# Rebalancing the expert outputs between the scatter path and the one-hot product path, with a second slot for weighed rows

A Trainium2 kernel in raw Bass, reviewed for correctness before it was run.

## The reference

~~~python
import numpy as np
import jax
import jax.numpy as jnp
def _softmax(x, axis=-1):
    return jax.nn.softmax(x, axis=axis)
def _gelu(x):
    return jax.nn.gelu(x, approximate=True)
def _silu(x):
    return jax.nn.silu(x)
def _sigmoid(x):
    return jax.nn.sigmoid(x)
def _layernorm(x, axis=-1, eps=1e-05):
    m = jnp.mean(x, axis=axis, keepdims=True)
    v = jnp.var(x, axis=axis, keepdims=True)
    return (x - m) / jnp.sqrt(v + eps)
def _scatter_add(tgt, idx, src, axis=0):
    return tgt.at[idx].add(src)
def _segment_sum(src, seg, n):
    return jax.ops.segment_sum(src, seg, n)
kernel_name = 'mk_adaln_d1_jaxref_r8_e43f67'
def setup_inputs(seed: int=0):
    np.random.seed(seed)
    _w = jnp.asarray
    def _L0_attn_setup():
        import jax, jax.numpy as jnp
        import numpy as np
        EPS = 1e-06
        N_HEADS = 16
        def _heads(t, B, N, H, Dk):
            return t.reshape(B, N, H, Dk).transpose(0, 2, 1, 3)
        key = jax.random.key(seed)
        ks = jax.random.split(key, 5)
        B, N, D = (64, 64, 128)
        x = jax.random.normal(ks[0], (B, N, D), dtype=jnp.float32)
        s = 0.02
        W_q = jax.random.normal(ks[1], (D, D), dtype=jnp.float32) * s
        W_k = jax.random.normal(ks[2], (D, D), dtype=jnp.float32) * s
        W_v = jax.random.normal(ks[3], (D, D), dtype=jnp.float32) * s
        W_o = jax.random.normal(ks[4], (D, D), dtype=jnp.float32) * s
        z = jnp.zeros((D,), dtype=jnp.float32)
        return {'x': x, 'W_q': W_q, 'b_q': z, 'W_k': W_k, 'b_k': z, 'W_v': W_v, 'b_v': z, 'W_o': W_o, 'b_o': z}
    _L0_attn_in = _L0_attn_setup()
    def _L0_ffn_setup():
        import jax, jax.numpy as jnp
        import numpy as np
        B, S, D = (4, 512, 128)
        E, F_EXP = (16, 256)
        F_C = 2.0
        F_SH = 256
        key = jax.random.key(seed)
        ks = jax.random.split(key, 8)
        s = 0.02
        return {'hidden_states': jax.random.normal(ks[0], (B, S, D), jnp.float32), 'gate_w': jax.random.normal(ks[1], (E, D), jnp.float32) * s, 'Wg': jax.random.normal(ks[2], (E, F_EXP, D), jnp.float32) * s, 'Wu': jax.random.normal(ks[3], (E, F_EXP, D), jnp.float32) * s, 'Wd': jax.random.normal(ks[4], (E, D, F_EXP), jnp.float32) * s, 'Ws_g': jax.random.normal(ks[5], (F_SH, D), jnp.float32) * s, 'Ws_u': jax.random.normal(ks[6], (F_SH, D), jnp.float32) * s, 'Ws_d': jax.random.normal(ks[7], (D, F_SH), jnp.float32) * s}
    _L0_ffn_in = _L0_ffn_setup()
    _L0_c = _w((lambda *s: np.random.randn(*s).astype(np.float32) * 0.05)(2, 128))
    _L0_wmod = _w((lambda *s: np.random.randn(*s).astype(np.float32) * 0.05)(128, 6 * 128) * 128 ** (-0.5))
    _d = {'L0_attn_x': _L0_attn_in['x'], 'L0_attn_W_q': _L0_attn_in['W_q'], 'L0_attn_b_q': _L0_attn_in['b_q'], 'L0_attn_W_k': _L0_attn_in['W_k'], 'L0_attn_b_k': _L0_attn_in['b_k'], 'L0_attn_W_v': _L0_attn_in['W_v'], 'L0_attn_b_v': _L0_attn_in['b_v'], 'L0_attn_W_o': _L0_attn_in['W_o'], 'L0_attn_b_o': _L0_attn_in['b_o'], 'L0_ffn_gate_w': _L0_ffn_in['gate_w'], 'L0_ffn_Wg': _L0_ffn_in['Wg'], 'L0_ffn_Wu': _L0_ffn_in['Wu'], 'L0_ffn_Wd': _L0_ffn_in['Wd'], 'L0_ffn_Ws_g': _L0_ffn_in['Ws_g'], 'L0_ffn_Ws_u': _L0_ffn_in['Ws_u'], 'L0_ffn_Ws_d': _L0_ffn_in['Ws_d'], 'L0_c': _L0_c, 'L0_wmod': _L0_wmod}
    _x0 = _d['L0_attn_x']
    _d['L0_attn_x'] = jax.random.normal(jax.random.fold_in(jax.random.key(seed), 1), (2, 1024, 128), dtype=_x0.dtype)
    del _x0
    return _d
def reference(L0_attn_x, L0_attn_W_q, L0_attn_b_q, L0_attn_W_k, L0_attn_b_k, L0_attn_W_v, L0_attn_b_v, L0_attn_W_o, L0_attn_b_o, L0_ffn_gate_w, L0_ffn_Wg, L0_ffn_Wu, L0_ffn_Wd, L0_ffn_Ws_g, L0_ffn_Ws_u, L0_ffn_Ws_d, L0_c, L0_wmod):
    def _L0_attn_ref(x, W_q, b_q, W_k, b_k, W_v, b_v, W_o, b_o):
        import jax, jax.numpy as jnp
        import numpy as np
        EPS = 1e-06
        N_HEADS = 16
        def _heads(t, B, N, H, Dk):
            return t.reshape(B, N, H, Dk).transpose(0, 2, 1, 3)
        B, N, Dm = x.shape
        H = N_HEADS
        Dk = Dm // H
        q = _heads(x @ W_q.T + b_q, B, N, H, Dk)
        k = _heads(x @ W_k.T + b_k, B, N, H, Dk)
        v = _heads(x @ W_v.T + b_v, B, N, H, Dk)
        dec = jnp.exp(-jnp.arange(N, dtype=jnp.float32) / N)[None, None, :, None]
        qf = jax.nn.relu(q) * dec
        kf = jax.nn.relu(k) * dec
        KV = jnp.einsum('bhnd,bhne->bhde', kf, v)
        Ksum = kf.sum(axis=2)
        denom = jnp.einsum('bhnd,bhd->bhn', qf, Ksum) + EPS
        out = jnp.einsum('bhnd,bhde->bhne', qf, KV) / denom[..., None]
        out = out.transpose(0, 2, 1, 3).reshape(B, N, Dm)
        return out @ W_o.T + b_o
    def _L0_ffn_ref(hidden_states, gate_w, Wg, Wu, Wd, Ws_g, Ws_u, Ws_d):
        import jax, jax.numpy as jnp
        import numpy as np
        B, S, D = (4, 512, 128)
        E, F_EXP = (16, 256)
        F_C = 2.0
        F_SH = 256
        b, s, d = hidden_states.shape
        e = gate_w.shape[0]
        cap = int(s * F_C / e)
        logits = jnp.einsum('bsd,ed->bse', hidden_states, gate_w)
        scores = jax.nn.softmax(logits, axis=-1).transpose(0, 2, 1)
        topk_w, topk_idx = jax.lax.top_k(scores, cap)
        x_tok = jnp.take_along_axis(hidden_states[:, None, :, :], topk_idx[..., None], axis=2)
        g = jnp.einsum('becd,efd->becf', x_tok, Wg)
        u = jnp.einsum('becd,efd->becf', x_tok, Wu)
        h = jax.nn.gelu(g, approximate=False) * u
        eo = jnp.einsum('becf,edf->becd', h, Wd) * topk_w[..., None]
        offs = (jnp.arange(b) * s)[:, None, None]
        flat_idx = (topk_idx + offs).reshape(-1)
        flat = jnp.zeros((b * s, d), hidden_states.dtype)
        flat = flat.at[flat_idx].add(eo.reshape(-1, d))
        out = flat.reshape(b, s, d)
        gs = jnp.einsum('bsd,fd->bsf', hidden_states, Ws_g)
        us = jnp.einsum('bsd,fd->bsf', hidden_states, Ws_u)
        shared = jnp.einsum('bsf,df->bsd', jax.nn.gelu(gs, approximate=False) * us, Ws_d)
        return out + shared
    x = L0_attn_x
    mod = (_silu(L0_c) @ L0_wmod).reshape(L0_c.shape[0], 6, 1, -1)
    sa, ca, ga, sb, cb, gb = (mod[:, 0], mod[:, 1], mod[:, 2], mod[:, 3], mod[:, 4], mod[:, 5])
    ga = (2 * (ga >= 0) - 1) * jnp.maximum(jnp.abs(ga), 0.25)
    gb = (2 * (gb >= 0) - 1) * jnp.maximum(jnp.abs(gb), 0.25)
    h = _layernorm(x, axis=-1) * (1 + ca) + sa
    x = x + ga * _L0_attn_ref(h, L0_attn_W_q, L0_attn_b_q, L0_attn_W_k, L0_attn_b_k, L0_attn_W_v, L0_attn_b_v, L0_attn_W_o, L0_attn_b_o)
    h = _layernorm(x, axis=-1) * (1 + cb) + sb
    x = x + gb * _L0_ffn_ref(h, L0_ffn_gate_w, L0_ffn_Wg, L0_ffn_Wu, L0_ffn_Wd, L0_ffn_Ws_g, L0_ffn_Ws_u, L0_ffn_Ws_d)
    return x
_drawn_inputs = setup_inputs
def setup_inputs(seed=0):
    import zlib
    import numpy as np
    out = dict(_drawn_inputs(seed))
    spreads = {'L0_attn_b_q': (0.0, 0.8),
     'L0_attn_b_k': (0.0, 0.8),
     'L0_attn_b_v': (0.0, 0.8),
     'L0_attn_b_o': (0.0, 0.306)}
    factors = {'L0_attn_W_q': 8.0,
     'L0_attn_W_k': 8.0,
     'L0_attn_W_v': 8.0,
     'L0_attn_W_o': 8.0,
     'L0_ffn_gate_w': 8.0,
     'L0_ffn_Wg': 8.0,
     'L0_ffn_Wu': 8.0,
     'L0_ffn_Wd': 8.0,
     'L0_ffn_Ws_g': 8.0,
     'L0_ffn_Ws_u': 8.0,
     'L0_ffn_Ws_d': 8.0}
    for name, (base, spread) in spreads.items():
        noise = np.random.default_rng([zlib.crc32(name.encode()), seed]).standard_normal(out[name].shape)
        drawn = base * np.exp(spread * noise) if base else spread * noise
        out[name] = jnp.asarray(drawn.astype(out[name].dtype))
    for name, factor in factors.items():
        out[name] = (out[name] * factor).astype(out[name].dtype)
    return out
~~~

## The kernel before

This version passed the check below.

Parts that the change does not touch are left out, as marked.

~~~python
from contextlib import ExitStack
import concourse.bass as bass
from concourse import mybir
P = 128
B, N, D = 2, 1024, 128
H = 16
E, F = 16, 256
CAP = 2 * N // E
FT = F // P
TILES = B * N // P
TPB = N // P
GT = 4
GROUPS = TILES // GT
GPB = GROUPS // B
GN = GT * P
HALF = N // 2
QUARTERS = HALF // P
ROUNDS = CAP // 8
ROWS = 2 * B * E
UNITS = 2 * B
WCOLS = 3 * FT * P
PAIRS = E // 2
WSLOTS = 4
XSLOTS = 2 * UNITS
AHEAD = 6
LN_EPS = 1e-5
F32 = mybir.dt.float32
F32R = mybir.dt.float32r
U32 = mybir.dt.uint32
ALU = mybir.AluOpType
ACT = mybir.ActivationFunctionType
AX_X = mybir.AxisListType.X
EARLY = {"c": (0, B), "bq": (B, B + 1), "eps": (B + 1, B + 2), "wmod": (B + 2, B + 2 + 6 * D)}
ATTN = {"wq": (0, 128), "wk": (128, 256), "wv": (256, 384), "wo": (384, 512), "bv": (512, 640),
        "bo": (640, 768), "gate": (768, 784)}
CONST = {"ident": (0, 128), "flip": (128, 256), "blocks": (256, 384), "heads": (384, 400),
         "dec": (400, 408), "epsdec": (408, 416)}
MOD_SA, MOD_CA, MOD_GA, MOD_SB, MOD_CB, MOD_GB = range(6)
def adaln_moe_block(nc, x, early, attn, bk_row, const, iota, wexp, out):
    xhat_rows = [nc.dram_tensor(f"xhat_rows{b}", [N, D], F32, kind="Internal").ap() for b in range(B)]
    base_rows = [nc.dram_tensor(f"base_rows{b}", [N, D], F32, kind="Internal").ap() for b in range(B)]
# ... lines 42 to 44 left out
    with ctx:
        def sb(name, shape, dt=F32):
            return ctx.enter_context(nc.sbuf_tensor(name, shape, dt))
        def sem(name):
            return ctx.enter_context(nc.semaphore(name))
# ... lines 50 to 75 left out
        gb_diag = sb("gb_diag", [P, B, P])
        gb_row = sb("gb_row", [P, B, D])
        wo_gated = sb("wo_gated", [P, B, D])
        bo_gated = sb("bo_gated", [P, B, D])
# ... lines 80 to 104 left out
        where = sb("where", [ROWS, CAP], U32)
        wheref = sb("wheref", [ROWS, CAP])
        lists = sb("lists", [P, 2, 2, B * E])
        first_wins = sb("first_wins", [P, B * E])
        second_place = sb("second_place", [P, B * E])
        place_gap = sb("place_gap", [P, B * E])
        place_add = sb("place_add", [P, B * E])
        chosen_w = sb("chosen_w", [P, E, B])
        chosen_at = sb("chosen_at", [P, E, B])
        chosen_row = sb("chosen_row", [P, E, B], U32)
        gelu_s = sb("gelu_s", [P, 2, FT, GN])
        up_s = sb("up_s", [P, 2, FT, GN])
        hid_s = sb("hid_s", [P, 2, FT, GN])
        xe = sb("xe", [P, XSLOTS, D])
        xeT = sb("xeT", [P, UNITS, P])
        gelu_e = sb("gelu_e", [P, UNITS, FT, P])
        hid_e = sb("hid_e", [P, UNITS, FT, P])
        weighed = sb("weighed", [P, B, D])
        back = sb("back", [P, B, N], F32R)
        eo_full = sb("eo_full", [P, B, D])
        eo_hi = sb("eo_hi", [P, B, D], F32R)
        eo_lo = sb("eo_lo", [P, B, D], F32R)
        base_sb = sb("base_sb", [P, TILES, D])
        moeT = sb("moeT", [P, GROUPS, GN])
        y_sb = sb("y_sb", [P, TILES, D])
        def col(t, table, name):
            a, b = table[name]
            return t[:, a:b]
        def group(t, g):
            return t[:, g * GT:(g + 1) * GT, :]
        def tiled(p, width=P):
            return p.rearrange("p (t q) -> p t q", q=width)
        ident, flip = col(const_sb, CONST, "ident"), col(const_sb, CONST, "flip")
        blocks, heads = col(const_sb, CONST, "blocks"), col(const_sb, CONST, "heads")
        dec, epsdec = col(const_sb, CONST, "dec"), col(const_sb, CONST, "epsdec")
        eps_col = col(early_sb, EARLY, "eps")
        wmod_at = EARLY["wmod"][0]
        def modulation(j, b):
            return mod[:, j * B + b:j * B + b + 1]
        def gate_col(which, b):
            return gates[:, which, b:b + 1]
        psum = ctx.enter_context(nc.psum_tensor("psum", [P, 8 * GN], F32))
        def banks(i, n=1):
            return psum[:, i * GN:(i + n) * GN]
        q_ps, k_ps, v_ps = banks(0), banks(1), banks(2)
        kv_ps = (banks(3), banks(0))
# ... lines 151 to 157 left out
        def norm_ps(n):
            return t_ps[n % 2] if n < GROUPS else route_ps[n - GROUPS]
        acc = (banks(0), banks(3), banks(5), banks(4))
        room = (banks(1), banks(2), banks(6), banks(7))
        hid_ps = room
        merge_ps = room[3]
        gu_ps, xeT_ps, eo_ps = room[0:2], room[2], room[3]
        x_in = [sem(f"x_in{g}") for g in range(GROUPS)]
        early_in, attn_in, const_in, bk_in = sem("early_in"), sem("attn_in"), sem("const_in"), sem("bk_in")
# ... lines 167 to 170 left out
        rows_in = [sem(f"rows_in{n}") for n in range(XSLOTS)]
        scattered = [sem(f"scattered{b}") for b in range(B)]
        base_in = [sem(f"base_in{b}") for b in range(B)]
        y_out = sem("y_out")
# ... lines 175 to 190 left out
        logit_mm = sem("logit_mm")
        top_done, shift_done, expd_done = sem("top_done"), sem("shift_done"), sem("expd_done")
        total_done, rtotal_done, score_done = sem("total_done"), sem("rtotal_done"), sem("score_done")
        scoresT_mm = sem("scoresT_mm")
        max_done, place_done, strike_done, wheref_done = (sem("max_done"), sem("place_done"), sem("strike_done"),
                                                          sem("wheref_done"))
        lists_mm, merge_steps, flip_mm = sem("lists_mm"), sem("merge_steps"), sem("flip_mm")
        sg_mm, su_mm = sem("sg_mm"), sem("su_mm")
        sgelu_done, sup_done, shid_done, sdown_mm = sem("sgelu_done"), sem("sup_done"), sem("shid_done"), sem("sdown_mm")
        xeT_mm, xeT_done, gu_mm = sem("xeT_mm"), sem("xeT_done"), sem("gu_mm")
        gelu_done, hid_done, eo_mm = sem("gelu_done"), sem("hid_done"), sem("eo_mm")
        weighed_done, lo_done = sem("weighed_done"), sem("lo_done")
        hi_done, back_done, back_mm = sem("hi_done"), sem("back_done"), sem("back_mm")
        moe_act, moe_dve, moeT_mm, y_done = sem("moe_act"), sem("moe_dve"), sem("moeT_mm"), sem("y_done")
        MOD_COPIED, MOD_SCALES = 1, 3
        LISTED, MERGED = 1, 8
        BE = B * E
        def second(u):
            return u // B == 1
        def number(p):
            k, odd = p
            return k * 2 + odd
        def before(p):
            k, odd = p
            return (k, 0) if odd else (k - 1, 1)
        def after(p):
            k, odd = p
            return (k + 1, 0) if odd else (k, 1)
        def x_slot(p, u):
            return p[1] * UNITS + u
        def w_slot(p, u):
            return p[1] * 2 + u // B
        FIRST, LAST = (0, 0), (PAIRS // 2 - 1, 1)
        def same(p, q):
            return isinstance(p[0], int) and p == q
        def all_steps(engine, step):
            for u in range(UNITS):
                step(FIRST, u)
            step(after(FIRST), 0)
            with engine.Fori(0, PAIRS // 2 - 1) as k:
                for u in range(1, UNITS):
                    step((k, 1), u)
                for u in range(UNITS):
                    step((k + 1, 0), u)
                step((k + 1, 1), 0)
            for u in range(1, UNITS):
                step(LAST, u)
        block = ctx.enter_context(nc.Block())
        @block.sync
        def _(sp):
            sp.dma_start(group(x_sb, 0), group(x_v, 0)).then_inc(x_in[0], 16)
            sp.dma_start(early_sb[:, :], early).then_inc(early_in, 16)
            sp.dma_start(group(x_sb, 1), group(x_v, 1)).then_inc(x_in[1], 16)
            sp.dma_start(const_sb[:, :], const).then_inc(const_in, 16)
            sp.dma_start(attn_sb[:, :], attn).then_inc(attn_in, 16)
            sp.dma_start(bk_sb[:, :], bk_row).then_inc(bk_in, 16)
            for g in range(2, GROUPS):
                sp.dma_start(group(x_sb, g), group(x_v, g)).then_inc(x_in[g], 16)
            sp.dma_start(wshared[:, :], wexp[E, :, :]).then_inc(shared_in, 16)
            sp.dma_start(iota_sb[:, :], iota).then_inc(iota_in, 16)
            for n in range(WSLOTS):
                sp.dma_start(wring[:, n, :], wexp[n, :, :]).then_inc(w_in[n], 16)
            for g in range(GROUPS):
                rows = slice((g % GPB) * GN, (g % GPB + 1) * GN)
                sp.wait_ge(x1_done, g + 1)
                sp.dma_start(base_rows[g // GPB][rows, :].rearrange("(t p) d -> p t d", p=P), group(xg, g)).then_inc(base_out, 16)
                sp.wait_ge(xhat_dve, (GROUPS + g + 1) * GT // 2)
                sp.wait_ge(xhat_pool, (GROUPS + g + 1) * GT // 2)
                sp.dma_start(xhat_rows[g // GPB][rows, :].rearrange("(t p) d -> p t d", p=P), group(xhat, g)).then_inc(rows_out, 16)
            with sp.Fori(1, PAIRS // 2) as k:
                for n in range(WSLOTS):
                    sp.wait_ge(eo_mm, (k - 1) * 2 * UNITS + B * (n + 1))
                    sp.dma_start(wring[:, n, :], wexp[bass.ds(k * WSLOTS + n, 1), :, :].rearrange("a p n -> p (a n)")).then_inc(w_in[n], 16)
            for b in range(B):
                sp.wait_ge(scattered[b], 16 * (PAIRS))
                sp.dma_start(base_sb[:, b * TPB:(b + 1) * TPB, :], base_rows[b].rearrange("(t p) d -> p t d", p=P))\
                    .then_inc(base_in[b], 16)
            for g in range(GROUPS):
                sp.wait_ge(y_done, g + 1)
                sp.dma_start(group(out_v, g), group(y_sb, g)).then_inc(y_out, 16)
            sp.wait_ge(y_out, 16 * GROUPS)
        @block.gpsimd
        def _(pool):
            def normalise(n, src):
                g = n % GROUPS
                pool.wait_ge(rstd_done, 2 * n + 2)
                if n >= GROUPS:
                    pool.wait_ge(xT_mm, g + 1)
                for t in range(GT // 2):
                    m = n * GT + t
                    pool.tensor_scalar(xhat[:, g * GT + t, :], src[:, g * GT + t, :], minus_mean[:, m:m + 1], rstd[:, m:m + 1],
                                       op0=ALU.add, op1=ALU.mult).then_inc(xhat_pool, 1)
            for n in range(GROUPS):
                normalise(n, x_sb)
            pool.wait_ge(gated_done, 2)
            for g in range(GROUPS):
                pool.tensor_tensor(group(xg, g), group(x_sb, g),
                                   bo_gated[:, g // GPB:g // GPB + 1, :].to_broadcast([P, GT, D]),
                                   op=ALU.add).then_inc(xg_done, 1)
            pool.wait_ge(gate_steps, 4)
            for b in range(B):
                pool.tensor_scalar(gb_diag[:, b, :], ident, gate_col(1, b), 0.0, op0=ALU.mult, op1=ALU.add).then_inc(gbdiag_done, 1)
            for n in range(GROUPS, 2 * GROUPS):
                normalise(n, xg)
            for c in range(GROUPS):
                for f in range(FT):
                    n = c * FT + f + 1
                    pool.wait_ge(sgelu_done, n)
                    pool.wait_ge(sup_done, n)
                    if c >= 2:
                        pool.wait_ge(sdown_mm, c - 1)
                    pool.tensor_tensor(hid_s[:, c % 2, f, :], gelu_s[:, c % 2, f, :], up_s[:, c % 2, f, :],
                                       op=ALU.mult).then_inc(shid_done, 1)
            def expert_batch(n):
                return n // B, n % B
            def gather(n):
                e, b = expert_batch(n)
                if n >= XSLOTS:
                    pool.wait_ge(xeT_mm, n - XSLOTS + 1)
                pool.indirect_dma_start(
                    out=xe[:, n % XSLOTS, :], out_offset=None, in_=xhat_rows[b],
                    in_offset=bass.IndirectOffsetOnAxis(ap=chosen_row[:, e, b:b + 1], axis=0)).then_inc(rows_in[n % XSLOTS], 16)
            def scatter(n):
                e, b = expert_batch(n)
                if n >= UNITS:
                    pool.wait_ge(scattered[b], 16 * (n // UNITS))
                pool.wait_ge(weighed_done, n // UNITS * B + b + 1)
                pool.indirect_dma_start(
                    out=base_rows[b], out_offset=bass.IndirectOffsetOnAxis(ap=chosen_row[:, e, b:b + 1], axis=0),
                    in_=weighed[:, b, :], in_offset=None, compute_op=ALU.add).then_inc(scattered[b], 16)
            pool.wait_ge(rows_out, 16 * GROUPS)
            pool.wait_ge(base_out, 16 * GROUPS)
            pool.wait_ge(merge_steps, MERGED)
            for n in range(-AHEAD, B * E):
                if n + AHEAD < B * E:
                    gather(n + AHEAD)
                if n >= 1 and not second((n - 1) % UNITS):
                    scatter(n - 1)
        @block.scalar
        def _(act):
            act.wait_ge(early_in, 16)
            act.activation(exp_c[:, :], col(early_sb, EARLY, "c"), ACT.Exp, scale=-1.0).then_inc(exp_c_done, 1)
            def norm_std(n):
                act.wait_ge(moments_done, (n + 1) * GT)
                act.activation(std[:, n * GT:(n + 1) * GT], moments[:, n * GT:(n + 1) * GT, 1], ACT.Sqrt,
                               bias=eps_col).then_inc(std_done, 1)
            def modulated(n, scale, shift):
                g = n % GROUPS
                act.wait_ge(xT_mm, n + 1)
                act.activation(group(hT, g), tiled(norm_ps(n)), ACT.Identity, scale=scale[:, g // GPB:g // GPB + 1],
                               bias=modulation(shift, g // GPB)).then_inc(hT_done, 1)
            def modulated_a(g):
                if g == 0:
                    act.wait_ge(mod_steps, MOD_SCALES)
                modulated(g, scale_a, MOD_SA)
# ... lines 346 to 383 left out
            for b in range(B):
                act.wait_ge(shift_done, (b + 1) * GPB)
                at = slice(b * TPB, (b + 1) * TPB)
                act.activation(expd[:, at, :], shifted[:, at, :], ACT.Exp).then_inc(expd_done, 1)
            act.wait_ge(gb_mm, 1)
            act.activation(gb_row[:, :, :], tiled(gb_ps[:, 0:B * D]), ACT.Copy).then_inc(gbrow_done, 1)
            for c in range(GROUPS):
                for f in range(FT):
                    n = c * FT + f + 1
                    act.wait_ge(sg_mm, n)
                    if c >= 2:
                        act.wait_ge(shid_done, n - 2 * FT)
                    act.activation(gelu_s[:, c % 2, f, :], hid_ps[f], ACT.Gelu).then_inc(sgelu_done, 1)
                    act.wait_ge(su_mm, n)
                    act.activation(up_s[:, c % 2, f, :], hid_ps[FT + f], ACT.Copy).then_inc(sup_done, 1)
            def evacuate_x(p, u):
                b = u % B
                act.wait_ge(xeT_mm, number(p) * UNITS + u + 1)
                act.activation(xeT[:, u, :], xeT_ps[:, u * P:(u + 1) * P], ACT.Identity,
                               scale=scale_b[:, b:b + 1], bias=modulation(MOD_SB, b)).then_inc(xeT_done, 1)
            def gelu(p, u):
                act.wait_ge(gu_mm, number(p) * UNITS + u + 1)
                act.activation(gelu_e[:, u, :, :], tiled(gu_ps[u % 2][:, 0:F]), ACT.Gelu).then_inc(gelu_done, 1)
            def high_part(p, u):
                b = u % B
                act.wait_ge(eo_mm, number(p) * UNITS + u + 1)
                if not same(p, FIRST):
                    act.wait_ge(back_mm, number(before(p)) * B + b + 1)
                act.activation(eo_hi[:, b, :], eo_ps[:, 0:D], ACT.Copy,
                               scale=chosen_w[:, bass.ds(number(p) * 2 + 1, 1), b]).then_inc(hi_done, 1)
                act.activation(eo_full[:, b, :], eo_ps[:, 0:D], ACT.Copy,
                               scale=chosen_w[:, bass.ds(number(p) * 2 + 1, 1), b]).then_inc(hi_done, 1)
            def step(p, u):
                if u + 1 < UNITS:
                    evacuate_x(p, u + 1)
                elif not same(p, LAST):
                    evacuate_x(after(p), 0)
                gelu(p, u)
                if u == 3:
                    high_part(p, 2)
                elif u == 0 and not same(p, FIRST):
                    high_part(before(p), 3)
            def gate_moe(g):
                act.wait_ge(back_mm, B * (PAIRS - 1) + g // GPB + 1)
                act.activation(moeT[:, g, :], acc[g], ACT.Copy, scale=gate_col(1, g // GPB)).then_inc(moe_act, 1)
            act.wait_ge(merge_steps, MERGED)
            evacuate_x(FIRST, 0)
            all_steps(act, step)
            high_part(LAST, UNITS - 1)
            for g in range(GROUPS - 1):
                gate_moe(g)
        @block.vector
        def _(dve):
            dve.memset(ones[:, :], 1.0).then_inc(ones_set, 1)
            dve.wait_ge(ones_set, 1)
            dve.tensor_copy(ones_two[:, :], ones[0:2, 0:P]).then_inc(ones_set, 1)
            def norm_stats(n, src):
                g = n % GROUPS
                for t in range(GT):
                    dve.bn_stats(stats[:, n * GT + t, :], src[:, g * GT + t, :]).then_inc(stats_done, 1)
                for t in range(GT):
                    dve.wait_ge(stats_done, n * GT + t + 1)
                    dve.bn_aggr(moments[:, n * GT + t, :], stats[:, n * GT + t, :]).then_inc(moments_done, 1)
            def normalise(n, src):
# ... lines 448 to 456 left out
                for t in range(GT // 2, GT):
                    m = n * GT + t
                    dve.tensor_scalar(xhat[:, g * GT + t, :], src[:, g * GT + t, :], minus_mean[:, m:m + 1], rstd[:, m:m + 1],
                                      op0=ALU.add, op1=ALU.mult).then_inc(xhat_dve, 1)
            dve.wait_ge(x_in[0], 16)
            norm_stats(0, x_sb)
# ... lines 463 to 482 left out
            dve.scalar_tensor_tensor(bk_parts[:, :], bk_sb[:, 0:D], bk_sb[:, D + 1:D + 2], bk_rest[:, :],
                                     op0=ALU.mult, op1=ALU.add).then_inc(bk_steps, 1)
            dve.wait_ge(x_in[2], 16)
            norm_stats(2, x_sb)
# ... lines 487 to 492 left out
            dve.wait_ge(gate_steps, 3)
            dve.scalar_tensor_tensor(gates[:, :, :], gate_sign[:, :, :], -1.0, gate_size[:, :, :], op0=ALU.add, op1=ALU.mult)\
                .then_inc(gate_steps, 1)
            dve.wait_ge(gate_steps, 4)
# ... lines 497 to 509 left out
            def heads_of(b):
                dve.wait_ge(kv_mm, (b + 1) * GPB)
                dve.tensor_copy(ksum[:, b:b + 1], kv_ps[b][:, D:D + 1]).then_inc(ksum_done, 1)
                dve.wait_ge(ksum_done, b + 1)
                dve.scalar_tensor_tensor(kv_full[:, b, :], col(attn_sb, ATTN, "bv"), ksum[:, b:b + 1],
                                         kv_ps[b][:, 0:D], op0=ALU.mult, op1=ALU.add).then_inc(kvfull_done, 1)
                dve.tensor_scalar_mul(kv_heads[:, b, D:D + H], heads, ksum[:, b:b + 1]).then_inc(kv_done, 1)
                dve.wait_ge(kvfull_done, b + 1)
                dve.tensor_tensor(kv_heads[:, b, 0:D], kv_full[:, b, :], blocks, op=ALU.mult).then_inc(kv_done, 1)
            for g in range(GROUPS):
                if g >= 2:
                    dve.wait_ge(kv_mm, g - 1)
                dec_g = dec[:, (g % GPB) * GT:(g % GPB + 1) * GT].unsqueeze(2)
                dve.tensor_copy(v_sb[:, g % 2, :, D:D + 1], dec_g).then_inc(v_done, 1)
                dve.wait_ge(v_mm, g + 1)
                dve.tensor_tensor(v_sb[:, g % 2, :, 0:D], tiled(v_ps), dec_g.to_broadcast([P, GT, D]),
                                  op=ALU.mult).then_inc(v_done, 1)
                if g == GPB:
                    heads_of(0)
            def divide(g):
                s = g % 2
                dve.wait_ge(o_mm, g + 1)
                if g >= 2:
                    dve.wait_ge(attT_mm, g - 1)
                eps_g = epsdec[:, (g % GPB) * GT:(g % GPB + 1) * GT]
                o = tiled(o_ps[s], 256)
                dve.tensor_tensor(den[:, s, :, :], o[:, :, D:D + H], eps_g.unsqueeze(2).to_broadcast([P, GT, H]),
                                  op=ALU.add).then_inc(den_done, 1)
                dve.wait_ge(den_done, g + 1)
                dve.reciprocal(rden[:, s, :, :], den[:, s, :, :]).then_inc(rden_done, 1)
# ... lines 540 to 544 left out
            def residual(g):
                dve.wait_ge(y_mm, g + 1)
                dve.wait_ge(xg_done, g + 1)
                dve.tensor_tensor(group(xg, g), group(xg, g), tiled(y_ps[g % 2]), op=ALU.add).then_inc(x1_done, 1)
                dve.wait_ge(x1_done, g + 1)
            def soften_in(g):
# ... lines 551 to 557 left out
            def soften_out():
                for b in range(B):
                    at = slice(b * TPB, (b + 1) * TPB)
                    dve.wait_ge(expd_done, b + 1)
                    dve.tensor_reduce(total[:, at], expd[:, at, :], axis=AX_X, op=ALU.add).then_inc(total_done, 1)
                dve.wait_ge(total_done, B)
                dve.reciprocal(rtotal[:, :], total[:, :]).then_inc(rtotal_done, 1)
# ... lines 565 to 573 left out
            for g in range(GROUPS):
                residual(g)
                norm_stats(GROUPS + g, xg)
                if g < GPB:
                    divide(g + 2)
                    normalise(GROUPS + g, xg)
# ... lines 580 to 587 left out
            for r in range(ROUNDS):
                at = slice(8 * r, 8 * r + 8)
                now, then = work[:, r % 2, :] if r else scoresT_ps[0:ROWS, :], work[:, (r + 1) % 2, :]
                if r:
                    dve.wait_ge(strike_done, r)
# ... lines 593 to 605 left out
            flipped = merge_ps[:, 4 * BE:6 * BE].rearrange("p (k r) -> p k r", k=2)
            def by_batch(a):
                return a.rearrange("p (b e) -> p b e", b=B)
            dve.tensor_scalar_add(second_place[:, :], flipped[:, 1, :], float(HALF)).then_inc(merge_steps, 1)
            dve.tensor_tensor(first_wins[:, :], lists[:, 0, 0, :], flipped[:, 0, :], op=ALU.is_ge).then_inc(merge_steps, 1)
            dve.wait_ge(merge_steps, LISTED + 1)
            dve.tensor_tensor(place_gap[:, :], lists[:, 1, 0, :], second_place[:, :], op=ALU.subtract).then_inc(merge_steps, 1)
            dve.tensor_tensor(chosen_w[:, :, :].rearrange("p e b -> p b e"), by_batch(lists[:, 0, 0, :]),
                              by_batch(flipped[:, 0, :]), op=ALU.max).then_inc(merge_steps, 1)
            dve.wait_ge(merge_steps, LISTED + 3)
            dve.tensor_tensor(place_add[:, :], place_gap[:, :], first_wins[:, :], op=ALU.mult).then_inc(merge_steps, 1)
            dve.wait_ge(merge_steps, LISTED + 5)
            for chosen in (chosen_row, chosen_at):
                dve.tensor_tensor(chosen[:, :, :].rearrange("p e b -> p b e"), by_batch(second_place[:, :]),
                                  by_batch(place_add[:, :]), op=ALU.add).then_inc(merge_steps, 1)
            def way_back(p, b):
                if not same(p, FIRST):
                    dve.wait_ge(back_mm, number(before(p)) * B + b + 1)
                dve.tensor_scalar(back[:, b, :], iota_sb[:, :], chosen_at[:, bass.ds(number(p) * 2 + 1, 1), b], None,
                                  op0=ALU.is_equal).then_inc(back_done, 1)
            def hidden(p, u):
                dve.wait_ge(gelu_done, number(p) * UNITS + u + 1)
                dve.tensor_tensor(hid_e[:, u, :, :], gelu_e[:, u, :, :], tiled(gu_ps[u % 2][:, F:2 * F]),
                                  op=ALU.mult).then_inc(hid_done, 1)
            def take_out(p, u):
                b = u % B
                w = chosen_w[:, bass.ds(number(p) * 2 + u // B, 1), b]
                if second(u):
                    dve.wait_ge(hi_done, (number(p) * B + b + 1) * 2)
                    dve.tensor_tensor(eo_lo[:, b, :], eo_full[:, b, :], eo_hi[:, b, :].bitcast(F32),
                                      op=ALU.subtract).then_inc(lo_done, 1)
                else:
                    if not same(p, FIRST):
                        dve.wait_ge(scattered[b], number(p) * 16)
                    dve.wait_ge(eo_mm, number(p) * UNITS + u + 1)
                    dve.scalar_tensor_tensor(weighed[:, b, :], eo_ps[:, 0:D], w, gb_row[:, b, :],
                                             op0=ALU.mult, op1=ALU.mult).then_inc(weighed_done, 1)
            def step(p, u):
                hidden(p, u)
                if u:
                    take_out(p, u - 1)
                elif not same(p, FIRST):
                    take_out(before(p), UNITS - 1)
                if second(u):
                    way_back(p, u % B)
            dve.wait_ge(iota_in, 16)
            dve.wait_ge(gbrow_done, 1)
            dve.wait_ge(merge_steps, MERGED)
            all_steps(dve, step)
            take_out(LAST, UNITS - 1)
            dve.wait_ge(back_mm, B * (PAIRS))
            dve.tensor_scalar_mul(moeT[:, GROUPS - 1, :], acc[GROUPS - 1], gate_col(1, B - 1)).then_inc(moe_dve, 1)
            for g in range(GROUPS):
                if g % GPB == 0:
                    dve.wait_ge(base_in[g // GPB], 16)
                dve.wait_ge(moeT_mm, g + 1)
                dve.tensor_tensor(group(y_sb, g), group(base_sb, g), tiled(room[g]), op=ALU.add).then_inc(y_done, 1)
        @block.tensor
        def _(pe):
            pe.wait_ge(ones_set, 1)
            for _ in range(WARM):
                pe.matmul(warm_ps, ones[:, 0:P], ones[:, :], start=True, stop=True)
            pe.wait_ge(silu_steps, 3)
            pe.wait_ge(early_in, 16)
            for j in range(6):
                last = pe.matmul(mod_ps[:, j * B:(j + 1) * B], early_sb[:, wmod_at + j * D:wmod_at + (j + 1) * D],
                                 silu_c[:, :], start=True, stop=True)
            last.then_inc(mod_mm, 1)
# ... lines 674 to 701 left out
            def sum_kv(g):
                pe.wait_ge(k_done, g + 1)
                pe.wait_ge(v_done, 2 * g + 2)
                if g == GPB:
                    pe.wait_ge(q_done, GROUPS)
                for t in range(GT):
                    n = (g % GPB) * GT + t
                    last = pe.matmul(kv_ps[g // GPB][:, 0:D + 1], k_sb[:, g % 2, t, :], v_sb[:, g % 2, t, :],
                                     start=n == 0, stop=n == TPB - 1)
                last.then_inc(kv_mm, 1)
# ... lines 712 to 733 left out
            def attend(g):
                b = g // GPB
                if g % GPB == 0:
                    pe.wait_ge(kv_done, 2 * b + 2)
                if g == 0:
# ... lines 739 to 756 left out
            def project(g):
                pe.wait_ge(attT_done, g + 1)
                if g < 2:
                    pe.wait_ge(kvfull_done, g + 1)
                else:
                    pe.wait_ge(x1_done, g - 1)
                for t in range(GT):
                    last = pe.matmul(y_ps[g % 2][:, t * D:(t + 1) * D], attT[:, g % 2, t, :], wo_gated[:, g // GPB, :],
                                     start=True, stop=True)
                last.then_inc(y_mm, 1)
# ... lines 767 to 844 left out
            shared_down(GROUPS - 2)
            shared_down(GROUPS - 1)
            def turn(p, u, first=False):
                pe.wait_ge(rows_in[x_slot(p, u)], (p[0] + 1) * 16)
                if not first:
                    pe.wait_ge(xeT_done, number(p) * UNITS + u)
                pe.transpose(xeT_ps[:, u * P:(u + 1) * P], xe[:, x_slot(p, u), :], ident).then_inc(xeT_mm, 1)
            def gate_up(p, u):
                if u % B == 0:
                    pe.wait_ge(w_in[w_slot(p, u)], (p[0] + 1) * 16)
                pe.wait_ge(xeT_done, number(p) * UNITS + u + 1)
                for j in range(2 * FT):
                    last = pe.matmul(gu_ps[u % 2][:, j * P:(j + 1) * P], wring[:, w_slot(p, u), j * P:(j + 1) * P], xeT[:, u, :],
                                     start=True, stop=True)
                last.then_inc(gu_mm, 1)
            def down(p, u):
                pe.wait_ge(hid_done, number(p) * UNITS + u + 1)
                if u == 0:
                    if not same(p, FIRST):
                        pe.wait_ge(hi_done, number(p) * B * 2)
                elif second(u - 1):
                    pe.wait_ge(hi_done, (number(p) * B + u - B) * 2)
                else:
                    pe.wait_ge(weighed_done, number(p) * B + u)
                for f in range(FT):
                    last = pe.matmul(eo_ps[:, 0:D], hid_e[:, u, f, :],
                                     wring[:, w_slot(p, u), (2 * FT + f) * P:(2 * FT + f + 1) * P], start=f == 0, stop=f == FT - 1)
                last.then_inc(eo_mm, 1)
            def put_back(p, b):
                pe.wait_ge(lo_done, number(p) * B + b + 1)
                pe.wait_ge(back_done, number(p) * B + b + 1)
                for k, part in enumerate((eo_hi, eo_lo)):
                    for c in range(GPB):
                        last = pe.matmul(acc[b * GPB + c], part[:, b, :], back[:, b, c * GN:(c + 1) * GN],
                                         start=False, stop=same(p, LAST) and k == 1, skip_group_check=True)
                last.then_inc(back_mm, 1)
            def step(p, u):
                if u + 1 < UNITS:
                    turn(p, u + 1)
                elif not same(p, LAST):
                    turn(after(p), 0)
                gate_up(p, u)
                if u:
                    down(p, u - 1)
                elif not same(p, FIRST):
                    down(before(p), UNITS - 1)
                if u < B and not same(p, FIRST):
                    put_back(before(p), u)
            pe.wait_ge(merge_steps, MERGED)
            turn(FIRST, 0, first=True)
            all_steps(pe, step)
            put_back(LAST, 0)
            down(LAST, UNITS - 1)
            def token_major(g):
                for t in range(GT):
                    last = pe.transpose(room[g][:, t * P:(t + 1) * P], moeT[:, g, t * P:(t + 1) * P], ident)
                last.then_inc(moeT_mm, 1)
            put_back(LAST, 1)
            for g in range(GROUPS - 1):
                pe.wait_ge(moe_act, g + 1)
                token_major(g)
            pe.wait_ge(moe_dve, 1)
            token_major(3)
WARM = 3
LATE_ROUND = 10
def kernel(L0_attn_x, L0_attn_W_q, L0_attn_b_q, L0_attn_W_k, L0_attn_b_k, L0_attn_W_v, L0_attn_b_v, L0_attn_W_o,
# ... lines 911 to 916 left out
    def a(v):
        return np.asarray(v)
    def wide(v):
        return np.broadcast_to(a(v)[None, :], (P, D))
    early = np.concatenate([a(L0_c).T, a(L0_attn_b_q)[:, None], np.full((P, 1), LN_EPS, f32), a(L0_wmod)], axis=1)
    attn = np.concatenate([a(L0_attn_W_q).T, a(L0_attn_W_k).T, a(L0_attn_W_v).T, a(L0_attn_W_o).T,
                           wide(L0_attn_b_v), wide(L0_attn_b_o), a(L0_ffn_gate_w).T], axis=1)
    bk_row = np.concatenate([np.tile(a(L0_attn_b_k), (2, 1)), np.array([[1, 0], [-1, 1]], f32)], axis=1)
# ... lines 925 to 927 left out
    const = np.concatenate([
        eye, eye[:, ::-1], (block_of[:, None] == block_of[None, :]).astype(f32),
        (block_of[:, None] == np.arange(H)[None, :]).astype(f32),
        decay.reshape(TPB, P).T, (f32(1e-6) / decay).astype(f32).reshape(TPB, P).T], axis=1)
    iota = np.tile(np.arange(N, dtype=f32), (P, 1))
    def expert_layout(wg, wu, wd):
        n = wg.shape[0]
        gate_up = np.concatenate([wg.transpose(0, 2, 1), wu.transpose(0, 2, 1)], axis=2)
        down = wd.transpose(0, 2, 1).reshape(n, FT, P, D).transpose(0, 2, 1, 3).reshape(n, P, FT * D)
        return np.concatenate([gate_up, down], axis=2)
    wexp = np.concatenate([expert_layout(a(L0_ffn_Wg), a(L0_ffn_Wu), a(L0_ffn_Wd)),
                           expert_layout(a(L0_ffn_Ws_g)[None], a(L0_ffn_Ws_u)[None], a(L0_ffn_Ws_d)[None])], axis=0)
    arrays = {"in_x": a(L0_attn_x), "in_early": early, "in_attn": attn, "in_bk_row": bk_row, "in_const": const,
              "in_iota": iota, "in_wexp": wexp}
    arrays = {k: np.ascontiguousarray(v) for k, v in arrays.items()}
    nc = bacc.Bacc("TRN2", target_bir_lowering=False, num_devices=1)
    args = [nc.dram_tensor(k, v.shape, F32, kind="ExternalInput").ap() for k, v in arrays.items()]
    args.append(nc.dram_tensor("out_y", (B, N, D), F32, kind="ExternalOutput").ap())
    adaln_moe_block(nc, *args)
    r = run_bass_kernel_spmd(nc, [arrays], core_ids=[0])
    return r.results[0]["out_y"]
~~~

## The change

Each pair of experts used to return its first expert by an accumulating scatter DMA and its second by one-hot matmuls into PSUM. The change keeps the product path only for the second expert of the first pair and of every odd pair, five products per batch, and scatters the other eleven experts, which takes matmul work off the tensor engine. `weighed` gains a second slot so that one scatter of a batch can be prepared while an earlier one drains. Waits are recomputed from `products_before` and `scatters_before`, and the rolled loop is rotated so that the special first pair is seen with literal indices.

~~~diff
--- before.py
+++ after.py
@@ -19,8 +19,9 @@
 ROWS = 2 * B * E
 UNITS = 2 * B
 WCOLS = 3 * FT * P
 PAIRS = E // 2
+PRODUCTS = PAIRS // 2 + 1
 WSLOTS = 4
 XSLOTS = 2 * UNITS
 AHEAD = 6
 LN_EPS = 1e-5
@@ -118,9 +119,9 @@
         xe = sb("xe", [P, XSLOTS, D])
         xeT = sb("xeT", [P, UNITS, P])
         gelu_e = sb("gelu_e", [P, UNITS, FT, P])
         hid_e = sb("hid_e", [P, UNITS, FT, P])
-        weighed = sb("weighed", [P, B, D])
+        weighed = sb("weighed", [P, 2, B, D])
         back = sb("back", [P, B, N], F32R)
         eo_full = sb("eo_full", [P, B, D])
         eo_hi = sb("eo_hi", [P, B, D], F32R)
         eo_lo = sb("eo_lo", [P, B, D], F32R)
@@ -204,10 +205,8 @@
         moe_act, moe_dve, moeT_mm, y_done = sem("moe_act"), sem("moe_dve"), sem("moeT_mm"), sem("y_done")
         MOD_COPIED, MOD_SCALES = 1, 3
         LISTED, MERGED = 1, 8
         BE = B * E
-        def second(u):
-            return u // B == 1
         def number(p):
             k, odd = p
             return k * 2 + odd
         def before(p):
@@ -222,19 +221,27 @@
             return p[1] * 2 + u // B
         FIRST, LAST = (0, 0), (PAIRS // 2 - 1, 1)
         def same(p, q):
             return isinstance(p[0], int) and p == q
+        def by_product(p, u):
+            return u >= B and (p[1] == 1 or same(p, FIRST))
+        def products_before(p):
+            return 0 if same(p, FIRST) else p[0] + 1
+        def scatters_before(p, u):
+            return number(p) * 2 + u // B - products_before(p)
         def all_steps(engine, step):
             for u in range(UNITS):
                 step(FIRST, u)
-            step(after(FIRST), 0)
+            for u in range(B):
+                step(after(FIRST), u)
             with engine.Fori(0, PAIRS // 2 - 1) as k:
-                for u in range(1, UNITS):
+                for u in range(B, UNITS):
                     step((k, 1), u)
                 for u in range(UNITS):
                     step((k + 1, 0), u)
-                step((k + 1, 1), 0)
-            for u in range(1, UNITS):
+                for u in range(B):
+                    step((k + 1, 1), u)
+            for u in range(B, UNITS):
                 step(LAST, u)
         block = ctx.enter_context(nc.Block())
         @block.sync
         def _(sp):
@@ -261,9 +268,9 @@
                 for n in range(WSLOTS):
                     sp.wait_ge(eo_mm, (k - 1) * 2 * UNITS + B * (n + 1))
                     sp.dma_start(wring[:, n, :], wexp[bass.ds(k * WSLOTS + n, 1), :, :].rearrange("a p n -> p (a n)")).then_inc(w_in[n], 16)
             for b in range(B):
-                sp.wait_ge(scattered[b], 16 * (PAIRS))
+                sp.wait_ge(scattered[b], 16 * (E - PRODUCTS))
                 sp.dma_start(base_sb[:, b * TPB:(b + 1) * TPB, :], base_rows[b].rearrange("(t p) d -> p t d", p=P))\
                     .then_inc(base_in[b], 16)
             for g in range(GROUPS):
                 sp.wait_ge(y_done, g + 1)
@@ -309,24 +316,26 @@
                     pool.wait_ge(xeT_mm, n - XSLOTS + 1)
                 pool.indirect_dma_start(
                     out=xe[:, n % XSLOTS, :], out_offset=None, in_=xhat_rows[b],
                     in_offset=bass.IndirectOffsetOnAxis(ap=chosen_row[:, e, b:b + 1], axis=0)).then_inc(rows_in[n % XSLOTS], 16)
-            def scatter(n):
-                e, b = expert_batch(n)
-                if n >= UNITS:
-                    pool.wait_ge(scattered[b], 16 * (n // UNITS))
-                pool.wait_ge(weighed_done, n // UNITS * B + b + 1)
+            def scatter(p, u):
+                e, b = number(p) * 2 + u // B, u % B
+                if scatters_before(p, u):
+                    pool.wait_ge(scattered[b], 16 * scatters_before(p, u))
+                pool.wait_ge(weighed_done, scatters_before(p, u) * B + b + 1)
                 pool.indirect_dma_start(
                     out=base_rows[b], out_offset=bass.IndirectOffsetOnAxis(ap=chosen_row[:, e, b:b + 1], axis=0),
-                    in_=weighed[:, b, :], in_offset=None, compute_op=ALU.add).then_inc(scattered[b], 16)
+                    in_=weighed[:, u // B, b, :], in_offset=None, compute_op=ALU.add).then_inc(scattered[b], 16)
             pool.wait_ge(rows_out, 16 * GROUPS)
             pool.wait_ge(base_out, 16 * GROUPS)
             pool.wait_ge(merge_steps, MERGED)
             for n in range(-AHEAD, B * E):
                 if n + AHEAD < B * E:
                     gather(n + AHEAD)
-                if n >= 1 and not second((n - 1) % UNITS):
-                    scatter(n - 1)
+                if n >= 1:
+                    i, u = (n - 1) // UNITS, (n - 1) % UNITS
+                    if not by_product((i // 2, i % 2), u):
+                        scatter((i // 2, i % 2), u)
         @block.scalar
         def _(act):
             act.wait_ge(early_in, 16)
             act.activation(exp_c[:, :], col(early_sb, EARLY, "c"), ACT.Exp, scale=-1.0).then_inc(exp_c_done, 1)
@@ -407,9 +416,9 @@
             def high_part(p, u):
                 b = u % B
                 act.wait_ge(eo_mm, number(p) * UNITS + u + 1)
                 if not same(p, FIRST):
-                    act.wait_ge(back_mm, number(before(p)) * B + b + 1)
+                    act.wait_ge(back_mm, (products_before(p) - 1) * B + b + 1)
                 act.activation(eo_hi[:, b, :], eo_ps[:, 0:D], ACT.Copy,
                                scale=chosen_w[:, bass.ds(number(p) * 2 + 1, 1), b]).then_inc(hi_done, 1)
                 act.activation(eo_full[:, b, :], eo_ps[:, 0:D], ACT.Copy,
                                scale=chosen_w[:, bass.ds(number(p) * 2 + 1, 1), b]).then_inc(hi_done, 1)
@@ -418,14 +427,15 @@
                     evacuate_x(p, u + 1)
                 elif not same(p, LAST):
                     evacuate_x(after(p), 0)
                 gelu(p, u)
-                if u == 3:
-                    high_part(p, 2)
-                elif u == 0 and not same(p, FIRST):
-                    high_part(before(p), 3)
+                if u == UNITS - 1:
+                    if by_product(p, u - 1):
+                        high_part(p, u - 1)
+                elif u == 0 and not same(p, FIRST) and by_product(before(p), UNITS - 1):
+                    high_part(before(p), UNITS - 1)
             def gate_moe(g):
-                act.wait_ge(back_mm, B * (PAIRS - 1) + g // GPB + 1)
+                act.wait_ge(back_mm, B * (PRODUCTS - 1) + g // GPB + 1)
                 act.activation(moeT[:, g, :], acc[g], ACT.Copy, scale=gate_col(1, g // GPB)).then_inc(moe_act, 1)
             act.wait_ge(merge_steps, MERGED)
             evacuate_x(FIRST, 0)
             all_steps(act, step)
@@ -619,9 +629,9 @@
                 dve.tensor_tensor(chosen[:, :, :].rearrange("p e b -> p b e"), by_batch(second_place[:, :]),
                                   by_batch(place_add[:, :]), op=ALU.add).then_inc(merge_steps, 1)
             def way_back(p, b):
                 if not same(p, FIRST):
-                    dve.wait_ge(back_mm, number(before(p)) * B + b + 1)
+                    dve.wait_ge(back_mm, (products_before(p) - 1) * B + b + 1)
                 dve.tensor_scalar(back[:, b, :], iota_sb[:, :], chosen_at[:, bass.ds(number(p) * 2 + 1, 1), b], None,
                                   op0=ALU.is_equal).then_inc(back_done, 1)
             def hidden(p, u):
                 dve.wait_ge(gelu_done, number(p) * UNITS + u + 1)
@@ -629,32 +639,33 @@
                                   op=ALU.mult).then_inc(hid_done, 1)
             def take_out(p, u):
                 b = u % B
                 w = chosen_w[:, bass.ds(number(p) * 2 + u // B, 1), b]
-                if second(u):
-                    dve.wait_ge(hi_done, (number(p) * B + b + 1) * 2)
+                if by_product(p, u):
+                    dve.wait_ge(hi_done, (products_before(p) * B + b + 1) * 2)
                     dve.tensor_tensor(eo_lo[:, b, :], eo_full[:, b, :], eo_hi[:, b, :].bitcast(F32),
                                       op=ALU.subtract).then_inc(lo_done, 1)
                 else:
                     if not same(p, FIRST):
-                        dve.wait_ge(scattered[b], number(p) * 16)
+                        other_slot = u >= B or (p[1] == 1 and not same(p, after(FIRST)))
+                        dve.wait_ge(scattered[b], (scatters_before(p, u) - other_slot) * 16)
                     dve.wait_ge(eo_mm, number(p) * UNITS + u + 1)
-                    dve.scalar_tensor_tensor(weighed[:, b, :], eo_ps[:, 0:D], w, gb_row[:, b, :],
+                    dve.scalar_tensor_tensor(weighed[:, u // B, b, :], eo_ps[:, 0:D], w, gb_row[:, b, :],
                                              op0=ALU.mult, op1=ALU.mult).then_inc(weighed_done, 1)
             def step(p, u):
                 hidden(p, u)
                 if u:
                     take_out(p, u - 1)
                 elif not same(p, FIRST):
                     take_out(before(p), UNITS - 1)
-                if second(u):
+                if by_product(p, u):
                     way_back(p, u % B)
             dve.wait_ge(iota_in, 16)
             dve.wait_ge(gbrow_done, 1)
             dve.wait_ge(merge_steps, MERGED)
             all_steps(dve, step)
             take_out(LAST, UNITS - 1)
-            dve.wait_ge(back_mm, B * (PAIRS))
+            dve.wait_ge(back_mm, B * PRODUCTS)
             dve.tensor_scalar_mul(moeT[:, GROUPS - 1, :], acc[GROUPS - 1], gate_col(1, B - 1)).then_inc(moe_dve, 1)
             for g in range(GROUPS):
                 if g % GPB == 0:
                     dve.wait_ge(base_in[g // GPB], 16)
@@ -858,22 +869,21 @@
                                      start=True, stop=True)
                 last.then_inc(gu_mm, 1)
             def down(p, u):
                 pe.wait_ge(hid_done, number(p) * UNITS + u + 1)
-                if u == 0:
-                    if not same(p, FIRST):
-                        pe.wait_ge(hi_done, number(p) * B * 2)
-                elif second(u - 1):
-                    pe.wait_ge(hi_done, (number(p) * B + u - B) * 2)
-                else:
-                    pe.wait_ge(weighed_done, number(p) * B + u)
+                if u or not same(p, FIRST):
+                    q, v = (p, u - 1) if u else (before(p), UNITS - 1)
+                    if by_product(q, v):
+                        pe.wait_ge(hi_done, (products_before(q) * B + v % B + 1) * 2)
+                    else:
+                        pe.wait_ge(weighed_done, scatters_before(q, v) * B + v % B + 1)
                 for f in range(FT):
                     last = pe.matmul(eo_ps[:, 0:D], hid_e[:, u, f, :],
                                      wring[:, w_slot(p, u), (2 * FT + f) * P:(2 * FT + f + 1) * P], start=f == 0, stop=f == FT - 1)
                 last.then_inc(eo_mm, 1)
             def put_back(p, b):
-                pe.wait_ge(lo_done, number(p) * B + b + 1)
-                pe.wait_ge(back_done, number(p) * B + b + 1)
+                pe.wait_ge(lo_done, products_before(p) * B + b + 1)
+                pe.wait_ge(back_done, products_before(p) * B + b + 1)
                 for k, part in enumerate((eo_hi, eo_lo)):
                     for c in range(GPB):
                         last = pe.matmul(acc[b * GPB + c], part[:, b, :], back[:, b, c * GN:(c + 1) * GN],
                                          start=False, stop=same(p, LAST) and k == 1, skip_group_check=True)
@@ -887,9 +897,9 @@
                 if u:
                     down(p, u - 1)
                 elif not same(p, FIRST):
                     down(before(p), UNITS - 1)
-                if u < B and not same(p, FIRST):
+                if u < B and not same(p, FIRST) and by_product(before(p), B):
                     put_back(before(p), u)
             pe.wait_ge(merge_steps, MERGED)
             turn(FIRST, 0, first=True)
             all_steps(pe, step)
~~~

## The check

The check is the build for the chip, then a run in the instruction-level simulator with its race detector on. The run must end, and the outputs must be finite and agree with the reference within bounds. The ways it can end:

A. it passes
B. a data race: two accesses to the same memory (SBUF, PSUM or DRAM) that nothing orders, a PSUM bank conflict among them
C. a semaphore race: a wait that different increments can meet, or an increment or clear that is not ordered with a wait and can change what the wait sees
D. deadlock or hang: instructions wait on each other for ever, whether the build finds the cycle, the simulator stops, or the run times out
E. NaN or inf turns up in an output or on the way
F. wrong values: finite, but they differ from the reference by more than the check allows
G. a read of memory that was never written or still holds another tile's data, or an access out of bounds
H. the build refuses the kernel: no space, an operand or instruction that the hardware rules do not allow, or a check of the builder such as low-precision accumulation
I. the chip stops the program with an error

## The review, before the run

**Counts.** `by_product` holds for pairs 0, 1, 3, 5 and 7, so there are five products, equal to `PRODUCTS = PAIRS // 2 + 1`. `products_before` gives 0,1,2,2,3,3,4,4 over the eight pairs, which is right. `scatters_before` for the scattered units gives 0 | 1 | 2,3 | 4 | 5,6 | 7 | 8,9 | 10. That is eleven per batch, matching `16 * (E - PRODUCTS)`.

**Product path, safe.**
- `high_part` and `way_back` wait for `back_mm >= (products_before(p) - 1) * B + b + 1`, the previous product of the same batch. This covers `eo_hi`, `eo_full`, `eo_lo` and `back`.
- `put_back` waits `lo_done` and `back_done` at `products_before(p) * B + b + 1`. The five calls are FIRST in the peeled steps, `(k, 1)` at the next even pair, and LAST after the loop.
- `gate_moe` waits for 9 or 10, and the vector engine waits for 10. Both agree with the ten increments.

**`eo_ps`, safe.** `down` waits for the previous unit's reader. `q` and `v` resolve correctly in the peeled steps (`before((0,1))` is literal FIRST) and in the loop. For example, `down((0,1),3)` needs `hi_done` 6, which is FIRST's 4 plus 2.

**`gu_ps`, `hid_e`, `gelu_e`, `xeT`, `wring`, safe.** Their ordering through `hid_done`, `eo_mm` and `xeT_mm` is as before.

**Pool, safe.** It is unrolled with integers. Each scatter waits for all earlier ones of its batch, so one increment of `scattered[b]` is in flight at a time, and `weighed_done` is numbered in unit order. No cycle of waits turned up: each engine needs only the same or earlier steps of the others, and PE only earlier ones.

**`weighed`, the least trusted place.** The vector engine writes `weighed[:, u // B, b, :]` and the scatter DMA reads it. Only this line orders a rewrite of slot 0 after that read: `dve.wait_ge(scattered[b], (scatters_before(p, u) - other_slot) * 16)`.

- Even pairs `(K,0)`, `u < B`: the wait is `3K-1` scatters. The previous user of slot 0 is scatter number `3K-2`, so this is right.
- Even pairs, `u >= B`: the wait is again `3K-1`. The previous user of slot 1 needs at most `3K-2`, so this is enough.
- Odd pairs with `K >= 1`: the wait is `3K`. The previous slot 0 user is number `3K-1`, so this is right.
- Pair `(0,1)`: FIRST put its second expert on the product path, so the previous scatter used the same slot 0 and nothing may be subtracted. The author handles this with `not same(p, after(FIRST))`.

`same` works only on literal indices (`isinstance(p[0], int)`). The peel is `for u in range(B): step(after(FIRST), u)`, and `step` runs `take_out(p, u - 1)`. The peeled steps therefore perform only `take_out(FIRST, 3)` and `take_out((0,1), 0)`.

`take_out((0,1), 1)` runs in the loop's first `step((k, 1), u)`, at `u = 2`, with symbolic `k`. There `same` is false and `other_slot` is true. The wait is `((2k+1)*2 - (k+1) - 1) * 16 = 48k`, which is 0 on trip `k = 0`, where 16 is needed.

The vector engine then overwrites `weighed[:, 0, 1, :]` with nothing proving that scatter 0 of batch 1 has finished reading it.

A transitive order does not exist either:
- The earlier wait on `scattered[0]` concerns batch 0's DMA.
- The gathers that unit 6 depends on go only to number 7, and Pool issues scatter(1) after gather(8).
- Pool itself waits for `scattered[1] >= 16` only in the scatter of this very unit, directly before its wait on `weighed_done >= 4`.
- PE, ACT and the loop on sync never wait on `scattered`.

The Trainium skill's DMA page says that the completion semaphore is the ordering a kernel author has. Four units of compute probably let the DMA finish in time, so values would likely be right, but the two accesses are unordered.

**Build.** `weighed` grows by 1 KiB per partition. Wait values now subtract one loop expression from another and a Python bool. Both are probably accepted.

Chances: A 12, B 79, C 2, D 2, E 0, F 2, G 1, H 2, I 0.

Forecast: B

## The result

The version failed with a data race.

~~~text
RaceCondition: Single-core race (core 0)
WRITE(weighed) without proper synchronization with prior op READ(weighed) that updates scattered1 to 16, but this WRITE only waited on scattered1 >= 0. The prior op is SDMA packets on SWDGE queue 0 (qPoolDynamic) engines 0,1,2,3,4,5,6,7,8,9,10,11,12,13,14,15 (#10 on engine 0).
Prior Instruction I-256 :  PL DMACopy out=[dt.float32@base_rows1_set:[[128, 1024], [1, 128]]] in=[dt.float32@weighed_set+128:[[512, 128], [1, 128]], dt.uint32@chosen_row_set+1:[[32, 128], [1, 1]], R[Pool_last_index_254]] queue=qPoolDynamic mode=Copy oob_is_err=True cce_op=AluOpType.add single_packet=False ant_dge_precooked=False  update:S[scattered1]+=16
Current Instruction I-1164 : DVE TensorScalarPtr out=[dt.float32@weighed_set+128:[[512, 128], [1, 128]]] in=[dt.float32@psum_set+3584:[[4096, 128], [1, 128]], dt.float32@chosen_w_set:R[DVE_tmp_1171][[32, 128], [2, 1]], dt.float32@gb_row_set+128:[[256, 128], [1, 128]]] op0=AluOpType.mult reverse0=False op1=AluOpType.mult reverse1=False apply_transpose=False is_tensor_scalar_addr=False is_scalar_tensor_tensor=True is_tensor_tensor_scan=False negate_second_output=False  update:S[weighed_done]++1
~~~

## The repair

A later version passed the same check. Against the failing version:

~~~diff
--- before.py
+++ after.py
@@ -221,33 +221,32 @@
             return p[1] * 2 + u // B
         FIRST, LAST = (0, 0), (PAIRS // 2 - 1, 1)
         def same(p, q):
             return isinstance(p[0], int) and p == q
         def by_product(p, u):
             return u >= B and (p[1] == 1 or same(p, FIRST))
         def products_before(p):
             return 0 if same(p, FIRST) else p[0] + 1
         def scatters_before(p, u):
-            return number(p) * 2 + u // B - products_before(p)
+            k, odd = p
+            return u // B if same(p, FIRST) else k * 3 + odd * 2 + u // B - 1
         def all_steps(engine, step):
             for u in range(UNITS):
                 step(FIRST, u)
-            for u in range(B):
+            for u in range(UNITS - 1):
                 step(after(FIRST), u)
             with engine.Fori(0, PAIRS // 2 - 1) as k:
-                for u in range(B, UNITS):
-                    step((k, 1), u)
+                step((k, 1), UNITS - 1)
                 for u in range(UNITS):
                     step((k + 1, 0), u)
-                for u in range(B):
+                for u in range(UNITS - 1):
                     step((k + 1, 1), u)
-            for u in range(B, UNITS):
-                step(LAST, u)
+            step(LAST, UNITS - 1)
         block = ctx.enter_context(nc.Block())
         @block.sync
         def _(sp):
             sp.dma_start(group(x_sb, 0), group(x_v, 0)).then_inc(x_in[0], 16)
             sp.dma_start(early_sb[:, :], early).then_inc(early_in, 16)
             sp.dma_start(group(x_sb, 1), group(x_v, 1)).then_inc(x_in[1], 16)
             sp.dma_start(const_sb[:, :], const).then_inc(const_in, 16)
             sp.dma_start(attn_sb[:, :], attn).then_inc(attn_in, 16)
             sp.dma_start(bk_sb[:, :], bk_row).then_inc(bk_in, 16)
~~~

## Which parts matter

Each of these was run through the same check:

- only the part of the repair at lines 230 to 230 (from `return number(p) * 2 + u // B - products_before(p)`) of the failing version: failed with a data race, as before

## Why

**The fault.** A rewrite of `weighed[:, u // B, b, :]` by the vector engine is meant to be ordered after the scatter DMA's read by `dve.wait_ge(scattered[b], (scatters_before(p, u) - other_slot) * 16)`. The subtraction allows the newest scatter of the batch to stay in flight when it used the other slot. That is wrong for pair `(0, 1)`: the first pair's second expert takes the product path, so the previous scatter of the batch used slot 0, the slot about to be written.

The exception is `other_slot = u >= B or (p[1] == 1 and not same(p, after(FIRST)))`. But `same` returns `isinstance(p[0], int) and p == q`, which is false for a loop register. It recognises pair `(0, 1)` only in peeled steps.

**The order of events.** `step(p, u)` on the vector engine runs `take_out(p, u - 1)`, one unit behind. The peel `for u in range(B): step(after(FIRST), u)` has u = 0 and 1, so of the units of pair `(0, 1)` it reaches only `take_out((0, 1), 0)` with a literal pair. That one waits for 16 on `scattered[0]`, so batch 0 is safe.

`take_out((0, 1), 1)` falls into the first step of the loop, `step((k, 1), u)` with u = B = 2. Here `other_slot` is true, and the wait is ((2k+1)·2 − (k+1) − 1)·16 = 48k. On trip k = 0 that is 0, where 16 is needed. Later trips get 48 and 96, which are right, because there a slot 1 scatter does lie between.

**The tool's message.** It agrees. The write goes to `weighed_set+128`, which is slot 0, batch 1. It waited on `scattered1 >= 0`. The earlier read is the DMA into `base_rows1_set` with `chosen_row_set+1`, the scatter of expert 0, batch 1, which raises `scattered1` to 16.

No other path orders the two. Pool waits for `scattered[1]` at 16 only in the scatter of this same rewritten slot, just before its wait for the rewrite's `weighed_done`.

**The repair.** The new `all_steps` removes the fault. `for u in range(UNITS - 1): step(after(FIRST), u)` peels u = 0, 1, 2, so `take_out((0, 1), 1)` is traced with a literal pair, `other_slot` is false and the wait becomes 16.

The loop now starts at `step((k, 1), UNITS - 1)`, whose `take_out((k, 1), 2)` is a product and does not wait on `scattered`. Scattered units of odd pairs inside the loop now come only from `step((k + 1, 1), u)`, where the pair index is at least 1 and the subtraction is valid.

The step count is unchanged: 4 + 3 + 3·8 + 1 = 32. This is a cure, since the missing wait now exists.

The rewritten `scatters_before` is algebraically the same: 4k + 2·odd + u//B − (k + 1) is 3k + 2·odd + u//B − 1, and FIRST gives u//B in both. Run alone, it failed with a data race, as before.

**Not settled.** The `all_steps` part without the new `scatters_before` was not run. Equal arithmetic says it should suffice. The runs do not show what the rewrite is for. The result names one race and shows no output values.

## On a chip

The accesses are just as unordered on a chip: if the scatter of expert 0, batch 1 were still reading `weighed` when the vector engine wrote expert 2's rows, it would add finite but wrong rows to expert 0's tokens. The Trainium skill's DMA page makes the completion semaphore the ordering that a kernel author has, and this wait asks for 0. How often the DMA would really be that late is shown by nothing here.

## The review in hindsight

The review was right, and the tool's message repeats its finding: batch 1, slot 0, a wait of 0 where 16 is needed. The deciding step was not to stop at `not same(p, after(FIRST))` as a handled special case. It asked which `take_out` calls the peeled steps really run, and the answer (`take_out((0,1), 0)` but not `take_out((0,1), 1)`) placed the missing one in the loop with symbolic `k`. Putting k = 0 into the wait then gave 48k = 0.

It also closed the escape through a transitive order, by checking Pool, the gathers and the other engines.

Small flaws remain. The list for `weighed` mixes zero-based scatter numbers ("number `3K-2`") with counts of finished scatters ("at most `3K-2`"), so a reader has to work out which is meant. The remark that four units of compute probably let the DMA finish rests on no timing.

## What to carry to other kernels

When a special case is recognised only for literal loop indices, list the calls that the peeled steps actually make, including those that run one or more units behind the step. Any special trip left to the rolled loop takes the general formula, so put the first trip's index into every wait there and compare it with the count needed. When a buffer gains a second slot and a wait is relaxed by one, check each place where consecutive users share a slot. A wait that evaluates to 0 on a reused buffer orders nothing.
